# A change to a kernel

A Trainium2 kernel in raw Bass. Each change is traced through the code before it is run; then its result is given, and at the end why.

## The inputs

From the reference program:

~~~python
kernel_name = 'mk_audio_tower_d2_tok_audfeat2048_r4_244dca'
~~~

The reference program's inputs, by name, type and shape:

~~~text
x: float32 [64, 375, 1]
L0_tok_W: float32 [512, 128]
L0_tok_b: float32 [512]
L0_attn_Wq: float32 [512, 512]
L0_attn_Wk: float32 [512, 512]
L0_attn_Wv: float32 [512, 512]
L0_attn_Wp: float32 [512, 512]
L0_ffn_router_w: float32 [512, 16]
L0_ffn_gate_w: float32 [16, 512, 192]
L0_ffn_up_w: float32 [16, 512, 192]
L0_ffn_down_w: float32 [16, 192, 512]
L1_attn_Wq: float32 [512, 512]
L1_attn_Wk: float32 [512, 128]
L1_attn_Wv: float32 [512, 128]
L1_attn_Wo: float32 [512, 512]
L1_ffn_SU_ug: float32 [512]
L1_ffn_SU_dp: float32 [2048]
L1_ffn_Wscale_ug: float32 [4096]
L1_ffn_Wscale_dp: float32 [512]
L1_ffn_W_up: float32 [2048, 512]
L1_ffn_W_gate: float32 [2048, 512]
L1_ffn_W_down: float32 [512, 2048]
~~~

## The kernel

This version passes the check below. Parts that the changes do not touch are left out, as marked.

~~~python
from contextlib import ExitStack
import concourse.bass as bass
from concourse import mybir
F32, F32R, BF16 = mybir.dt.float32, mybir.dt.float32r, mybir.dt.bfloat16
ALU = mybir.AluOpType
ACT = mybir.ActivationFunctionType
AX = mybir.AxisListType.X
P = 128
TILES = 2
TOK = TILES * P
T = 4
C = 512
KC = C // P
H, D = 16, 32
# ... lines 15 to 17 left out
E, F = 16, 192
# ... lines 19 to 21 left out
I = 2048
FC = I // P
FCH = KC * 2 * P
LN_EPS, Q_EPS = 1e-5, 1e-5
MAGIC = 12582912.0
# ... lines 27 to 29 left out
class Order:
    def __init__(self, eng, sem):
        self.eng, self.sem, self.n, self.of = eng, sem, 0, [0] * TILES
    def mark(self, ins, tile=None):
        ins.then_inc(self.sem, 1)
        self.n += 1
        self.of = [self.n if tile in (None, t) else n for t, n in enumerate(self.of)]
    def settle(self, tile=None):
        self.eng.wait_ge(self.sem, self.n if tile is None else self.of[tile])
def tower(nc, patches, tok_w, tok_b, att_w, router, moe_gu, moe_dn, l1_w, vec_cols, ws_dp, ffn_w,
          down_w, consts, out):
    with ExitStack() as ctx:
        def sb(name, shape, dt=F32, scope=ctx):
            return scope.enter_context(nc.sbuf_tensor(f"s_{name}", shape, dt))
        def sem(name):
            return ctx.enter_context(nc.semaphore(name))
        bank = [ctx.enter_context(nc.psum_tensor(f"bank{i}", [P, 512], F32)) for i in range(8)]
# ... lines 47 to 62 left out
        bias = sb("bias", [P, C])
# ... lines 64 to 70 left out
        xt_hi = sb("xt_hi", [P, KC, TOK], F32R)
        xt_lo = sb("xt_lo", [P, KC, TOK], F32R)
# ... lines 73 to 76 left out
        rw_lo = sb("rw_lo", [P, KC, E], F32R)
# ... lines 78 to 82 left out
        vare = sb("vare", [P, TILES])
        fold = bias
        rstd = sb("rstd", [P, TILES])
# ... lines 86 to 92 stand in the diff
        ld_l1, ld_down = sem("ld_l1"), sem("ld_down")
        ld_ffn = [sem(f"ld_ffn{g}") for g in range(4)]
        stored = sem("stored")
        dve_ord, act_ord, pool_ord = sem("dve_ord"), sem("act_ord"), sem("pool_ord")
        con_ready, pool_con = sem("con_ready"), sem("pool_con")
        emb_done, var_ready, rstd_ready = sem("emb_done"), sem("var_ready"), sem("rstd_ready")
        half_ready, sign_done = sem("half_ready"), sem("sign_done")
        abs_done, tot_done, tern_ready = sem("abs_done"), sem("tot_done"), sem("tern_ready")
        qx_ready, qxt_done, qxt_ready, qkv0_done = sem("qx_ready"), sem("qxt_done"), sem("qxt_ready"), sem("qkv0_done")
        kvq_ready, scl_done, krep_done, krep_used = sem("kvq_ready"), sem("scl_done"), sem("krep_done"), sem("krep_used")
        arg_ready, exp_done = sem("arg_ready"), sem("exp_done")
        xn_ready, xnt_done, xt_hi_ready, xt_ready = sem("xn_ready"), sem("xnt_done"), sem("xt_hi_ready"), sem("xt_ready")
        proj_done = sem("proj_done")
        rw_ready, router_t_done, st_copied = sem("rw_ready"), sem("router_t_done"), sem("st_copied")
        router_done, comb_ready, combt_done = sem("router_done"), sem("comb_ready"), sem("combt_done")
        cth_ready, ct_ready = sem("cth_ready"), sem("ct_ready")
        guh_ready, gu_ready, dnh_ready, dn_ready = sem("guh_ready"), sem("gu_ready"), sem("dnh_ready"), sem("dn_ready")
        gu_part, cb_done, dn_done, fold_done = sem("gu_part"), sem("cb_done"), sem("dn_done"), sem("fold_done")
        silu_done, mul_done, h_raw, h_hi, h_ready = sem("silu_done"), sem("mul_done"), sem("h_raw"), sem("h_hi"), sem("h_ready")
        w1h_ready, w1_ready = sem("w1h_ready"), sem("w1_ready")
        qkv1_done, q1_ready, kv1_ready = sem("qkv1_done"), sem("q1_ready"), sem("kv1_ready")
        rep1_done = sem("rep1_done")
        hads_ready, xf_done, xfh_ready, xf_ready = sem("hads_ready"), sem("xf_done"), sem("xfh_ready"), sem("xf_ready")
        fwh_ready, fw_ready, fg_done, fu_done = sem("fwh_ready"), sem("fw_ready"), sem("fg_done"), sem("fu_done")
        fsilu, fglu, fh_hi, fh_ready = sem("fsilu"), sem("fglu"), sem("fh_hi"), sem("fh_ready")
        hd_done, hd_copied, hd_read = sem("hd_done"), sem("hd_copied"), sem("hd_read")
        u_raw, u_hi, u_ready, wdh_ready, wd_ready, down_done = sem("u_raw"), sem("u_hi"), sem("u_ready"), sem("wdh_ready"), sem("wd_ready"), sem("down_done")
        out_ready, pe_wake = sem("out_ready"), sem("pe_wake")
# ... lines 121 to 127 stand in the diff
            B["gu_hi"] = [sb(f"gu_hi{j}", [P, KC, GU], F32R, s) for j in range(2)]
            B["gu_lo"] = [sb(f"gu_lo{j}", [P, KC, GU], F32R, s) for j in range(2)]
            with ExitStack() as s2:
                A["patches"] = sb("patches", [P, TOK], F32, s2)
# ... lines 132 to 134 left out
                A["rep_b"] = sb("rep_b", [P, T, P], BF16, s2)
                A["asum"] = sb("asum", [P, 4, KC], F32, s2)
                A["sw"] = sb("sw", [P, 4], F32, s2)
                A["half"] = sb("half", [P, 4], F32, s2)
                A["xn"] = sb("xn0", [P, TILES, C], F32, s2)
# ... lines 140 to 143 left out
                A["am3"] = sb("am3", [P, TILES, 3, H], F32, s2)
# ... lines 145 to 148 left out
                A["kvq"] = sb("kvq", [P, TILES, 2, C], BF16, s2)
                A["sc"] = sb("sc0", [P, 4, TILES, T, H], F32, s2)
# ... lines 151 to 158 left out
                B["xn"] = sb("xn1", [P, TILES, C], F32, s2)
# ... lines 160 to 164 left out
        with ExitStack() as s:
            L["o_hi"] = sb("o1_hi", [P, KC, C], F32R, s)
            L["o_lo"] = sb("o1_lo", [P, KC, C], F32R, s)
            L["xn"] = sb("xn2", [P, TILES, C], F32, s)
            L["q"] = sb("q1", [P, TILES, C], F32, s)
            L["kv"] = sb("kv1", [P, TILES, 2 * KV * D], F32, s)
            L["prod"] = sb("prod1", [P, TILES, T, C], F32, s)
            L["sc"] = sb("sc1", [P, 4, TILES, T, H], F32, s)
            L["sh"] = sb("sh1", [P, 3, TILES, H], F32, s)
            M["w_hi"] = [sb(f"f_hi{j}", [P, KC, 2 * P], F32R, s) for j in range(2)]
            M["w_lo"] = [sb(f"f_lo{j}", [P, KC, 2 * P], F32R, s) for j in range(2)]
            M["hads"] = sb("hads", [P, 2, KC, P], F32R, s)
        with ExitStack() as s:
            M["silu"] = [sb(f"fs{j}", [P, TOK], F32, s) for j in range(2)]
            M["h"] = [sb(f"fh{j}", [P, TOK], F32, s) for j in range(2)]
            M["h_hi"] = [sb(f"fhh{j}", [P, TOK], F32R, s) for j in range(4)]
            M["h_lo"] = [sb(f"fhl{j}", [P, TOK], F32R, s) for j in range(4)]
            M["a"] = sb("fa", [P, 2, TOK], F32, s)
            M["u"] = sb("u", [P, 4, TOK], F32, s)
# ... lines 184 to 189 stand in the diff
        qkv1_raw = l1_raw[:, 0:KC * QKV1].rearrange("p (k n) -> p k n", k=KC)
        o1_raw = l1_raw[:, KC * QKV1:].rearrange("p (k n) -> p k n", k=KC)
        def moe_gu_raw(e):
            return moe_raw[:, e % 4 * KC * GU:(e % 4 + 1) * KC * GU].rearrange("p (k n) -> p k n", k=KC)
# ... lines 194 to 196 left out
        def ffn_chunk_raw(f):
            return ffn_raw[:, f * FCH:(f + 1) * FCH].rearrange("p (k n) -> p k n", k=KC)
        def rest_half(e):
# ... lines 200 to 205 stand in the diff
            return ap.unsqueeze(2).to_broadcast([P, H, D])
        def over_s(ap):
            return ap.unsqueeze(2).to_broadcast([P, TILES, T, H])
        block = ctx.enter_context(nc.Block())
        def tb(t, n):
            return bank[4 * t + n]
        @block.sync
# ... lines 213 to 219 stand in the diff
            sp.dma_start(cols[:], vec_cols).then_inc(ld_small, 16)
            sp.dma_start(wsdp[:], ws_dp.to_broadcast([P, C])).then_inc(ld_small, 16)
            sp.dma_start(router_raw[:], router).then_inc(ld_small, 16)
            for e in range(2):
                sp.dma_start(moe_gu_raw(e), moe_gu[e]).then_inc(ld_gu[e], 16)
            sp.dma_start(moe_dn_raw(0), moe_dn[0]).then_inc(ld_dn[0], 16)
            for e in range(2, 4):
                sp.dma_start(moe_gu_raw(e), moe_gu[e]).then_inc(ld_gu[e], 16)
            sp.dma_start(moe_dn_raw(1), moe_dn[1]).then_inc(ld_dn[1], 16)
            sp.dma_start(l1_raw[:], l1_w).then_inc(ld_l1, 16)
            sp.wait_ge(tern_ready, 4)
            sp.dma_start(big_raw[:], down_w).then_inc(ld_down, 16)
            for p in range(2, PAIRS):
                for e in (2 * p, 2 * p + 1):
                    sp.wait_ge(gu_ready, e - 3)
                    sp.dma_start(moe_gu_raw(e), moe_gu[e]).then_inc(ld_gu[e % 4], 16)
                sp.wait_ge(dn_ready, p - 1)
                sp.dma_start(moe_dn_raw(p), moe_dn[p]).then_inc(ld_dn[p % 2], 16)
            sp.wait_ge(gu_ready, E)
            sp.wait_ge(dn_ready, PAIRS)
            for g in range(4):
                if g == 2:
                    sp.wait_ge(qkv1_done, 2 * TILES)
                sp.dma_start(ffn_raw[:, 4 * g * FCH:4 * (g + 1) * FCH], ffn_w[g]).then_inc(ld_ffn[g], 16)
            for t in range(TILES):
                sp.wait_ge(out_ready, t + 1)
                sp.dma_start(out[t], h[:, t, :]).then_inc(stored, 16)
            sp.wait_ge(stored, 16 * TILES)
        @block.gpsimd
        def _(pool):
# ... lines 250 to 255 left out
            pool.wait_ge(ld_con, 16)
            pool.tensor_copy(ident_b[:], ident).then_inc(con_ready, 1)
            pool.tensor_copy(A["rep_b"][:], rep_f).then_inc(con_ready, 1)
            pool.tensor_copy(ident_r[:], ident[0:E, 0:E]).then_inc(con_ready, 1)
# ... lines 260 to 263 left out
            for e in range(2):
                pool.wait_ge(guh_ready, e + 1)
                pool.tensor_tensor(B["gu_lo"][e][:], moe_gu_raw(e), B["gu_hi"][e][:].bitcast(F32), ALU.subtract
                                   ).then_inc(gu_ready, 1)
# ... lines 268 to 289 left out
            pool.sem_inc(fold_done, 1)
# ... lines 291 to 295 left out
            pool.wait_ge(ld_small, 48)
# ... lines 297 to 302 left out
            pool.tensor_tensor(L["o_lo"][:], o1_raw, L["o_hi"][:].bitcast(F32), ALU.subtract).then_inc(o1_ready, 1)
            for f in range(2):
                pool.wait_ge(fwh_ready, f + 1)
                pool.tensor_tensor(M["w_lo"][f][:], ffn_chunk_raw(f), M["w_hi"][f][:].bitcast(F32), ALU.subtract
                                   ).then_inc(fw_ready, 1)
            rsqrt(3)
        @block.scalar
        def _(act):
            junk = Order(act, act_ord)
            def abs_sums(m):
# ... lines 313 to 318 left out
                act.sem_inc(abs_done, 1)
# ... lines 320 to 323 left out
            def exp(n, src, dst):
                act.wait_ge(arg_ready, n + 1)
                act.activation(dst, src, ACT.Exp).then_inc(exp_done, 1)
# ... lines 327 to 331 left out
            def gu_high(e):
                act.wait_ge(ld_gu[e % 4], 16 * (e // 4 + 1))
                if e >= 2:
                    act.wait_ge(gu_part, 3 * (e - 1))
                act.copy(B["gu_hi"][e % 2][:], moe_gu_raw(e)).then_inc(guh_ready, 1)
            def sign(m):
                act.wait_ge(half_ready, HALF_AT[m])
                if m >= 2:
                    act.wait_ge(tern_ready, m - 1)
# ... lines 341 to 352 left out
            act.wait_ge(ld_small, 48)
# ... lines 354 to 362 left out
            def gate_silu(e):
                j, up, ga = e % 2, rest_half(e), gate_half(e)
                act.wait_ge(gu_part, 3 * e + 1)
                act.activation(B["silu"][j][:, 0, :], tb(j, 1)[:, 0:TOK], ACT.Silu).then_inc(silu_done, 1)
                act.wait_ge(gu_part, 3 * e + 3)
                act.activation(B["silu"][j][up, 1, :], tb(j, 3)[ga, 0:TOK], ACT.Silu).then_inc(silu_done, 1)
# ... lines 369 to 378 left out
            act.wait_ge(h_ready0, 2)
            act.wait_ge(router_t_done, 1)
            act.copy(B["scores_t"][:], bank[0][0:E, 0:TOK]).then_inc(st_copied, 1)
# ... lines 382 to 393 stand in the diff
                hidden_high(e)
                if 4 <= e < 4 + KC:
                    if e == 4:
# ... lines 397 to 401 left out
            for t in range(TILES):
                act.wait_ge(qkv1_done, 2 * t + 1)
                act.copy(L["kv"][:, t, :], tb(t, 3)[:, 0:2 * KV * D]).then_inc(kv1_ready, 1)
                act.wait_ge(qkv1_done, 2 * t + 2)
                act.activation(L["q"][:, t, :], tb(t, 2)[:], ACT.Copy, scale=float(D) ** -0.5).then_inc(q1_ready, 1)
            act.copy(L["o_hi"][:], o1_raw).then_inc(o1h_ready, 1)
            def f_high(f):
# ... lines 409 to 412 left out
                act.copy(M["w_hi"][f % 2][:], ffn_chunk_raw(f)).then_inc(fwh_ready, 1)
            exp(2, L["sc"][:, 2], L["sc"][:, 3])
            f_high(0)
            f_high(1)
            xt_high(6)
# ... lines 418 to 426 stand in the diff
                    act.wait_ge(fold_done, 1)
                if c >= 4:
                    act.wait_ge(down_done, c - 3)
                act.copy(wd_hi[:, c % 4, :], down_raw[:, c, :]).then_inc(wdh_ready, 1)
            def u_high(g):
# ... lines 432 to 434 left out
                act.copy(M["u_hi"][g % 2][:], M["u"][:]).then_inc(u_hi, 1)
            for f in range(FC):
# ... lines 437 to 445 left out
                act.copy(M["h_hi"][f % 4][:], M["h"][j][:]).then_inc(fh_hi, 1)
                if f % 4 == 2:
# ... lines 448 to 450 left out
                    act.copy(M["a"][:], tb(0, 3)[:].rearrange("p (i n) -> p i n", i=2)).then_inc(hd_copied, 1)
# ... lines 452 to 460 left out
        def _(pe):
            def transposes(n, src, t):
                pe.wait_ge(xn_ready, n + 1)
                for k in range(KC):
                    last = pe.transpose(tb(t, XT_BANK[n // 2])[:, k * P:(k + 1) * P], src[:, t, k * P:(k + 1) * P], ident)
                last.then_inc(xnt_done, 1)
            def split_products(dst, x, w_hi, w_lo, first=True, last=True):
                x_hi, x_lo = x
                pe.matmul(dst, x_hi, w_hi, start=first, stop=False)
                pe.matmul(dst, x_hi, w_lo, start=False, stop=False)
                return pe.matmul(dst, x_lo, w_hi, start=False, stop=last)
            def xt(k, t):
# ... lines 473 to 482 stand in the diff
            def weight_totals(a, b, dst):
                pe.wait_ge(abs_done, b)
                pe.matmul(dst, onesf[:], A["asum"][:, a:b, :], start=True, stop=True).then_inc(tot_done, 1)
            pe.wait_ge(con_ready, 5)
            weight_totals(0, 2, bank[3][:, 0:2 * KC])
            for t in range(TILES):
                pe.wait_ge(qx_ready, t + 1)
                ps = tb(t, 1)[:].bitcast(BF16)
                for k in range(KC):
                    last = pe.transpose(ps[:, k * P:(k + 1) * P], A["qx"][:, t, k * P:(k + 1) * P], ident_b[:])
                last.then_inc(qxt_done, 1)
            weight_totals(2, 3, bank[7][:, 0:KC])
            pe.wait_ge(qxt_ready, 2)
            for m in range(3):
                pe.wait_ge(tern_ready, m + 1)
                for t in range(TILES):
                    for k in range(KC):
                        last = pe.matmul(tb(t, (0, 2, 3)[m])[:], A["qxt"][:, t, k, :], tern[m][:, k, :],
                                         start=(k == 0), stop=(k == KC - 1))
                    last.then_inc(qkv0_done, 1)
            weight_totals(3, 4, bank[5][:, 0:KC])
            pe.wait_ge(kvq_ready, 1)
            for t in range(TILES):
                for s in range(T):
# ... lines 507 to 528 stand in the diff
                    pe.matmul(tb(t, 0)[:], x_hi, A["tern_p"][:, k, :], start=(k == 0), stop=False)
                    last = pe.matmul(tb(t, 0)[:], x_lo, A["tern_p"][:, k, :], start=False, stop=(k == KC - 1))
                last.then_inc(proj_done, 1)
# ... lines 532 to 537 stand in the diff
                last = split_products(bank[0][0:E, 0:TOK], (rw_hi[:, k, :], rw_lo[:, k, :]), xt_hi[:, k, :], xt_lo[:, k, :],
                                      k == 0, k == KC - 1)
            last.then_inc(router_t_done, 1)
            def combine(e):
                dst = tb(e % 2, 2)[:, TOK:2 * TOK]
                one_e = ident_r[:, e:e + 1].to_broadcast([E, P])
                pe.matmul(dst, one_e, B["ct_hi"][:], start=True, stop=False)
                pe.matmul(dst, one_e, B["ct_lo"][:], start=False, stop=True).then_inc(cb_done, 1)
            def gu(e, parts=range(3)):
                j = e % 2
                pe.wait_ge(gu_ready, e + 1)
# ... lines 549 to 551 left out
                for n in parts:
                    dst = tb(j, n + 1)[:, 0:TOK]
                    for k in range(KC):
                        w_hi = B["gu_hi"][j][:, k, n * P:(n + 1) * P]
                        w_lo = B["gu_lo"][j][:, k, n * P:(n + 1) * P]
                        pe.matmul(dst, w_hi, xt_hi[:, k, :], start=(k == 0), stop=False)
                        pe.matmul(dst, w_hi, xt_lo[:, k, :], start=False, stop=False)
                        last = pe.matmul(dst, w_lo, xt_hi[:, k, :], start=False, stop=(k == KC - 1))
                    last.then_inc(gu_part, 1)
                    if n == 1 and e >= 2:
                        combine(e)
            def dn(p):
                q = p % 2
                pe.wait_ge(dn_ready, p + 1)
                for n in range(3):
                    pe.wait_ge(h_ready, 4 * p + (1, 3, 4)[n])
                    for t in range(TILES):
                        x = (B["ht_hi"][q][:, n, t * P:(t + 1) * P], B["ht_lo"][q][:, n, t * P:(t + 1) * P])
                        last = split_products(tb(t, 0)[:], x, B["dn_hi"][:, n, :], B["dn_lo"][:, n, :],
                                              p == 0 and n == 0, p == PAIRS - 1 and n == 2)
                last.then_inc(dn_done, 1)
            gu(0, (0,))
            pe.wait_ge(st_copied, 1)
            for t in range(TILES):
                last = pe.transpose(bank[4][:, t * E:(t + 1) * E], B["scores_t"][:, t * P:(t + 1) * P], ident[0:E, 0:E])
            last.then_inc(router_done, 1)
# ... lines 578 to 580 left out
            for t in range(TILES):
                last = pe.transpose(bank[0][0:E, t * P:(t + 1) * P], B["top"][:, 7, t, :], ident)
            last.then_inc(combt_done, 1)
# ... lines 584 to 590 left out
                dn(p)
                if p + 1 < PAIRS:
                    gu(2 * p + 3)
# ... lines 594 to 599 stand in the diff
                for dst, a, b in ((tb(t, 3)[:, 0:QKV1 - C], C, QKV1), (tb(t, 2)[:], 0, C)):
                    for k in range(KC):
                        last = split_products(dst, xt(k, t), w1_hi[:, k, a:b], w1_lo[:, k, a:b], k == 0, k == KC - 1)
                    last.then_inc(qkv1_done, 1)
                pe.wait_ge(kv1_ready, t + 1)
                for s in range(T):
                    pe.matmul(tb(t, s // 2)[:, s % 2 * 256:s % 2 * 256 + 256], rep_f[:, s, :], L["kv"][:, t, :],
                              start=True, stop=True).then_inc(rep1_done, 1)
# ... lines 608 to 615 stand in the diff
                                          k == 0, k == KC - 1)
                last.then_inc(proj_done, 1)
# ... lines 618 to 623 stand in the diff
                dst = tb(i // 2, 2)[:, i % 2 * TOK:(i % 2 + 1) * TOK]
                for k in range(KC):
# ... lines 626 to 632 stand in the diff
                pe.wait_ge(fw_ready, f + 1)
                if f >= 2:
                    pe.wait_ge(fsilu, f - 1)
                    pe.wait_ge(fglu, f - 1)
                for n, done in ((0, fg_done), (1, fu_done)):
# ... lines 638 to 646 stand in the diff
                if g >= 2:
                    pe.wait_ge(hd_read if g % 2 else hd_copied, g // 2)
                for i in range(2):
                    dst = tb(g % 2, 3)[:, i * TOK:(i + 1) * TOK]
                    for c in range(2):
                        for n, part in enumerate((M["h_hi"], M["h_lo"])):
                            last = pe.matmul(dst, had[:, i * c, :], part[(2 * g + c) % 4][:],
                                             start=(c == 0 and n == 0), stop=(c == 1 and n == 1))
                last.then_inc(hd_done, 1)
# ... lines 656 to 658 left out
            def down(c):
                pe.wait_ge(wd_ready, c + 1)
                pe.wait_ge(u_ready, c // 4 + 1)
                for t in range(TILES):
                    last = down_tile(c, t)
                last.then_inc(down_done, 1)
# ... lines 665 to 673 left out
            for t in range(TILES):
                for c in range(FC - 4, FC):
# ... lines 676 to 678 left out
                    last = down_tile(c, t)
                last.then_inc(down_done, 1)
        @block.vector
        def _(dve):
            o = Order(dve, dve_ord)
            def norm(n, xn):
                if n >= 1:
                    dve.sem_inc(pe_wake, 1)
# ... lines 687 to 693 left out
                dve.tensor_scalar(vare[:], mv[:, :, 1], LN_EPS, None, ALU.add).then_inc(var_ready, 1)
                dve.wait_ge(rstd_ready, n + 1)
                return [dve.tensor_scalar(xn[:, t, :], h[:, t, :], mv[:, t, 0:1], rstd[:, t:t + 1],
                                          ALU.subtract, ALU.mult) for t in range(TILES)]
            def rounded(dst, src):
                return dve.tensor_scalar(dst, src, MAGIC, -MAGIC, ALU.add, ALU.add)
            def xt_low(n):
                t = n % TILES
                dve.wait_ge(xt_hi_ready, n + 1)
# ... lines 703 to 708 stand in the diff
            for t, ins in enumerate(norm(0, A["xn"])):
                o.mark(ins, t)
            am, z = A["amax"], A["z"]
            for t in range(TILES):
                o.settle(t)
                o.mark(dve.tensor_reduce(am[:, 0, t:t + 1], A["xn"][:, t, :], AX, ALU.max, apply_absolute_value=True), t)
            o.settle()
            o.mark(dve.tensor_scalar(am[:, 1, :], am[:, 0, :], Q_EPS, None, ALU.max))
# ... lines 717 to 721 left out
                o.mark(dve.tensor_scalar(z[:, t, :], A["xn"][:, t, :], am[:, 2, t:t + 1], 127.0, ALU.mult, ALU.mult), t)
# ... lines 723 to 726 left out
            def weight_scales(a, b, src):
                sw = A["sw"][:, a:b]
                o.mark(dve.tensor_reduce(sw, src.rearrange("p (m k) -> p m k", k=KC), AX, ALU.add))
                o.settle()
                o.mark(dve.tensor_scalar(sw, sw, 1.0 / (C * C), Q_EPS, ALU.mult, ALU.max))
                o.settle()
                dve.tensor_scalar(A["half"][:, a:b], sw, 0.5, None, ALU.mult).then_inc(half_ready, 1)
            def ternary(m):
                dst = tern[m] if m < 3 else A["tern_p"]
                dve.wait_ge(sign_done, m + 1)
                dve.wait_ge(half_ready, HALF_AT[m])
                dve.scalar_tensor_tensor(dst[:], att_raw[m], A["half"][:, m:m + 1], A["sign"][m % 2][:], ALU.is_gt, ALU.min
                                         ).then_inc(tern_ready, 1)
            dve.wait_ge(tot_done, 1)
# ... lines 741 to 743 left out
            dve.tensor_reduce(A["asum"][:, 2, :], att_raw[2], AX, ALU.add, apply_absolute_value=True).then_inc(abs_done, 1)
            ternary(0)
            dve.wait_ge(tot_done, 2)
# ... lines 747 to 749 left out
            sc, sh, prod = A["sc"], A["sh"], prod0
            am3, g3, f3, c3 = A["am3"], A["g3"], A["f3"], A["c3"]
            o.mark(dve.tensor_tensor(c3[:], A["sw"][:, 0:3].unsqueeze(1).to_broadcast([P, TILES, 3]),
                                     am[:, 3, :].unsqueeze(2).to_broadcast([P, TILES, 3]), ALU.mult))
            for m in range(3):
                for t in range(TILES):
# ... lines 756 to 761 stand in the diff
            o.settle()
            o.mark(dve.tensor_scalar(am3[:], am3[:], Q_EPS, None, ALU.max))
            o.settle()
            o.mark(dve.reciprocal(f3[:], am3[:]))
            dve.tensor_scalar(g3[:], am3[:], 1.0 / 127.0, None, ALU.mult).then_inc(kvq_ready, 1)
# ... lines 767 to 770 left out
            for m in range(3):
                for t in range(TILES):
                    o.settle(t)
                    o.mark(dve.tensor_tensor(heads(z[:, t, :]), heads(tb(t, (0, 2, 3)[m])[:]), over_d(f3[:, t, m, :]),
                                             ALU.mult), t)
                for t in range(TILES):
                    o.settle(t)
                    if m:
                        rounded(A["kvq"][:, t, m - 1, :], z[:, t, :]).then_inc(kvq_ready, 1)
                    else:
# ... lines 781 to 788 stand in the diff
                return ap.rearrange("p t s h -> p t h s")
            def softmax_arg(sc, sh):
                o.settle()
                o.mark(dve.tensor_reduce(sh[:, 0], over_keys(sc[:, 1]), AX, ALU.max))
                o.settle()
                dve.tensor_tensor(sc[:, 2], sc[:, 1], over_s(sh[:, 0]), ALU.subtract).then_inc(arg_ready, 1)
            def softmax_weights(sc, sh):
                o.mark(dve.tensor_reduce(sh[:, 1], over_keys(sc[:, 3]), AX, ALU.add))
                o.settle()
                o.mark(dve.reciprocal(sh[:, 2], sh[:, 1]))
# ... lines 799 to 817 stand in the diff
                for t in range(TILES):
                    dve.wait_ge(krep_done, 2 * s + t + 1)
# ... lines 820 to 826 stand in the diff
            o.mark(dve.tensor_tensor(sc[:, 1], sc[:, 2], over_s(sh[:, 5]), ALU.mult))
            softmax_arg(sc, sh)
            dve.wait_ge(exp_done, 1)
            softmax_weights(sc, sh)
            o.mark(dve.tensor_reduce(sh[:, 3], over_keys(sc[:, 0]), AX, ALU.max))
            o.settle()
            o.mark(dve.tensor_scalar(sh[:, 3], sh[:, 3], Q_EPS, None, ALU.max))
            o.settle()
            o.mark(dve.reciprocal(sh[:, 4], sh[:, 3]))
            o.mark(dve.tensor_scalar(sh[:, 3], sh[:, 3], 1.0 / 127.0, None, ALU.mult))
            o.settle()
            o.mark(dve.tensor_tensor(sc[:, 1], sc[:, 0], over_s(sh[:, 4]), ALU.mult))
            o.settle()
            o.mark(dve.tensor_scalar(sc[:, 1], sc[:, 1], 127.0, MAGIC, ALU.mult, ALU.add))
            o.settle()
            o.mark(dve.scalar_tensor_tensor(sc[:, 0], sc[:, 1], -MAGIC, scl[:, :, :, 1, :], ALU.add, ALU.mult))
# ... lines 843 to 900 stand in the diff
                dve.wait_ge(guh_ready, e + 1)
                dve.tensor_tensor(B["gu_lo"][e % 2][:], moe_gu_raw(e), B["gu_hi"][e % 2][:].bitcast(F32), ALU.subtract
                                  ).then_inc(gu_ready, 1)
# ... lines 904 to 907 left out
            for ins in norm(1, B["xn"]):
                ins.then_inc(xn_ready, 1)
# ... lines 910 to 934 left out
            o.mark(dve.scalar_tensor_tensor(top[:, 6], top[:, 4], -2.0, prob, ALU.mult, ALU.add))
            o.settle()
            pick(top[:, 6], 1)
            o.mark(dve.tensor_tensor(tops[:, 4, :], tops[:, 1, :], tops[:, 2, :], ALU.add))
            o.mark(dve.tensor_tensor(top[:, 5], top[:, 4], top[:, 5], ALU.add))
            o.settle()
            o.mark(dve.reciprocal(tops[:, 5, :], tops[:, 4, :]))
# ... lines 942 to 951 stand in the diff
                dve.wait_ge(silu_done, 2 * e + 1)
                dve.wait_ge(gu_part, 3 * e + 2)
                dve.wait_ge(cb_done, e + 1)
                dve.tensor_tensor(hm[:, 0, :], tb(j, 2)[:, 0:TOK], B["silu"][j][:, 0, :], ALU.mult).then_inc(mul_done, 1)
                dve.wait_ge(silu_done, 2 * e + 2)
                dve.tensor_tensor(hm[half, 1, :], tb(j, 3)[half, 0:TOK], B["silu"][j][half, 1, :], ALU.mult
                                  ).then_inc(mul_done, 1)
# ... lines 959 to 965 stand in the diff
                dve.wait_ge(h_hi, 2 * e + 2)
                dve.tensor_tensor(B["ht_lo"][q][:, j, :], hm[:, 0, :], B["ht_hi"][q][:, j, :].bitcast(F32), ALU.subtract
# ... lines 968 to 971 left out
            for t in range(TILES):
                o.mark(dve.tensor_tensor(h[:, t, :], tb(t, 0)[:], h[:, t, :], ALU.add), t)
            for ins in norm(2, L["xn"]):
                ins.then_inc(xn_ready, 1)
# ... lines 976 to 979 left out
            def rep(t, s, part):
                at = s % 2 * 256 + part * KV * D
                return tb(t, s // 2)[:, at:at + KV * D].rearrange("p (g d) -> p g d", g=KV) \
                    .unsqueeze(2).to_broadcast([P, KV, GRP, D])
            def over_tiles(ap):
                return ap.unsqueeze(1).to_broadcast([P, TILES, T, H])
            sc, sh, prod = L["sc"], L["sh"], L["prod"]
            for t in range(TILES):
                dve.wait_ge(q1_ready, t + 1)
# ... lines 989 to 995 stand in the diff
            softmax_arg(sc, sh)
            dve.wait_ge(exp_done, 3)
            softmax_weights(sc, sh)
            for t in range(TILES):
# ... lines 1000 to 1009 stand in the diff
                o.mark(dve.tensor_tensor(h[:, t, :], tb(t, 3)[:], h[:, t, :], ALU.add), t)
            dve.wait_ge(xn_ready, 8)
            for ins in norm(3, M["xn"]):
                ins.then_inc(xn_ready, 1)
            dve.wait_ge(ld_small, 48)
            o.mark(dve.scalar_tensor_tensor(wsu_c, wsu_c, float(I) ** -0.5, sudp_c, ALU.mult, ALU.mult))
            xt_low(8)
# ... lines 1017 to 1024 stand in the diff
                dve.wait_ge(fwh_ready, f + 1)
                dve.tensor_tensor(M["w_lo"][f % 2][:], ffn_chunk_raw(f), M["w_hi"][f % 2][:].bitcast(F32), ALU.subtract
                                  ).then_inc(fw_ready, 1)
            def quad(g):
# ... lines 1029 to 1033 left out
                dve.tensor_tensor(M["u"][:, 0:2, :], M["a"][:], odd, ALU.add).then_inc(hd_read, 1)
                dve.tensor_tensor(M["u"][:, 2:4, :], M["a"][:], odd, ALU.subtract).then_inc(u_raw, 1)
# ... lines 1036 to 1066 left out
            for t in range(TILES):
# ... lines 1068 to 1071 left out
                dve.tensor_tensor(h[:, t, :], y, h[:, t, :], ALU.add).then_inc(out_ready, 1)
# ... lines 1073 to 1130 left out
~~~

## The check

Each version is built for the chip and then run in the instruction-level simulator with its race detector on. The run must end, and the outputs must be finite and agree with the reference within bounds. A version can fail by a data race, a semaphore race, a deadlock, NaN or inf, wrong values, a read of memory that it has not written, or a refusal by the build. The simulator fills memory that was never written with NaN and refuses most reads of bytes that still belong to an earlier tile.

## Change 1, to the kernel above

~~~diff
--- before.py
+++ after.py
@@ -86,7 +86,7 @@
         router_raw = sb("router_raw", [P, KC, E])
         neg_half = sb("neg_half", [P, TILES])
         onesf = sb("onesf", [P, P])
-        ld_in, ld_con, ld_small = sem("ld_in"), sem("ld_con"), sem("ld_small")
+        ld_in, ld_bias, ld_con, ld_small = sem("ld_in"), sem("ld_bias"), sem("ld_con"), sem("ld_small")
         ld_att = [sem(f"ld_att{m}") for m in range(4)]
         ld_gu = [sem(f"ld_gu{s}") for s in range(4)]
         ld_dn = [sem(f"ld_dn{s}") for s in range(2)]
@@ -121,7 +121,7 @@
         h_ready0, rw_hi_ready, proj_read = sem("h_ready0"), sem("rw_hi_ready"), sem("proj_read")
         o1h_ready, o1_ready = sem("o1h_ready"), sem("o1_ready")
         XT_BANK = (1, 1, 1, 2, 1)
-        WARM = (18, 16, 16, 14, 14)
+        WARM, FILL = (18, 13, 34, 18, 16), 7
         HALF_AT = (1, 1, 2, 3)
         A, B, L, M = {}, {}, {}, {}
         with ExitStack() as s:
@@ -184,6 +184,8 @@
             M["u_hi"] = [sb(f"u_hi{j}", [P, 4, TOK], F32R, s) for j in range(2)]
             with ExitStack() as s2:
                 M["xn"] = sb("xn3", [P, TILES, C], F32, s2)
+                M["xf_hi"] = sb("xf_hi", [P, KC, TOK], F32R, s2)
+                M["xf_lo"] = sb("xf_lo", [P, KC, TOK], F32R, s2)
             M["u_lo"] = [sb(f"u_lo{j}", [P, 4, TOK], F32R, s) for j in range(2)]
         att_raw = [big_raw[:, m * KC * C:(m + 1) * KC * C].rearrange("p (k n) -> p k n", k=KC) for m in range(4)]
         down_raw = big_raw[:, :].rearrange("p (f n) -> p f n", f=FC)
@@ -200,6 +202,8 @@
             return slice(64 * (e % 2), 64 * (e % 2) + 64)
         def gate_half(e):
             return slice(64 - 64 * (e % 2), 128 - 64 * (e % 2))
+        def rep_count(n, t):
+            return TILES * n + t + 1 if n < T else TILES * T + T * t + n - T + 1
         def heads(ap):
             return ap.rearrange("p (h d) -> p h d", h=H)
         def over_d(ap):
@@ -213,7 +217,7 @@
         def _(sp):
             sp.dma_start(A["patches"][:], patches).then_inc(ld_in, 16)
             sp.dma_start(A["tok_w"][:], tok_w).then_inc(ld_in, 16)
-            sp.dma_start(bias[:], tok_b.to_broadcast([P, C])).then_inc(ld_in, 16)
+            sp.dma_start(bias[:], tok_b.to_broadcast([P, C])).then_inc(ld_bias, 16)
             sp.dma_start(con[:], consts).then_inc(ld_con, 16)
             for m in range(4):
                 sp.dma_start(big_raw[:, m * KC * C:(m + 1) * KC * C], att_w[m]).then_inc(ld_att[m], 16)
@@ -382,12 +386,13 @@
             exp(1, B["top"][:, 0], B["top"][:, 1])
             dn_high(0)
             gate_silu(0)
+            gu_high(2)
             act.wait_ge(combt_done, 1)
             act.copy(B["ct_hi"][:], bank[0][0:E, 0:TOK]).then_inc(cth_ready, 1)
             for e in range(E):
                 if e >= 1:
                     gate_silu(e)
-                if e + 2 < E:
+                if 0 < e < E - 2:
                     gu_high(e + 2)
                 if e % 2 == 0 and e > 0:
                     dn_high(e // 2)
@@ -418,9 +423,9 @@
             xt_high(7)
             xt_high(8)
             xt_high(9)
-            act.wait_ge(xf_done, 1)
             for n in range(2):
-                act.activation(xt_hi[:, 2 * n:2 * n + 2, :], tb(n, 2)[:].rearrange("p (k n) -> p k n", k=2),
+                act.wait_ge(xf_done, n + 1)
+                act.activation(M["xf_hi"][:, 2 * n:2 * n + 2, :], tb(n, 2)[:].rearrange("p (k n) -> p k n", k=2),
                                ACT.Copy, scale=float(C) ** -0.5).then_inc(xfh_ready, 1)
             def wd_high(c):
                 if c == 0:
@@ -473,10 +478,12 @@
                 return xt_hi[:, k, t * P:(t + 1) * P], xt_lo[:, k, t * P:(t + 1) * P]
             def warm_up(n, spare_bank, count):
                 pe.wait_ge(pe_wake, n)
+                keep_warm(spare_bank, count)
+            def keep_warm(spare_bank, count):
                 for _ in range(count):
                     pe.matmul(spare_bank[:, 0:TOK], had[:, 0, :], had[:].rearrange("p i n -> p (i n)"),
                               start=True, stop=True)
-            pe.wait_ge(ld_in, 48)
+            pe.wait_ge(ld_in, 32)
             for t in range(TILES):
                 pe.matmul(tb(t, 0)[:], A["patches"][:, t * P:(t + 1) * P], A["tok_w"][:], start=True, stop=True
                           ).then_inc(emb_done, 1)
@@ -507,22 +514,29 @@
                     at = (t * T + s) * 2 * H
                     last = pe.matmul(bank[1][:, at:at + 2 * H], rep_f[:, s, :], A["g3"][:, t, 1:3, :], start=True, stop=True)
             last.then_inc(scl_done, 1)
-            for n in range(2 * T):
+            def repeat(n, t):
+                if n == 0:
+                    pe.wait_ge(kvq_ready, 2 + t)
+                if n == 2:
+                    pe.wait_ge(kvq_ready, 4 + t)
+                if n >= 3:
+                    pe.wait_ge(krep_used, rep_count(n - 3, t))
+                pe.matmul(tb(t, (0, 2, 3)[n % 3])[:], A["rep_b"][:, n % T, :], A["kvq"][:, t, n // T, :],
+                          start=True, stop=True).then_inc(krep_done, 1)
+            for n in range(T):
                 for t in range(TILES):
-                    if n == 0:
-                        pe.wait_ge(kvq_ready, 2 + t)
-                    if n == 2:
-                        pe.wait_ge(kvq_ready, 4 + t)
-                    if n >= 3:
-                        pe.wait_ge(krep_used, 2 * (n - 3) + t + 1)
-                    pe.matmul(tb(t, (0, 2, 3)[n % 3])[:], A["rep_b"][:, n % T, :], A["kvq"][:, t, n // T, :],
-                              start=True, stop=True).then_inc(krep_done, 1)
+                    repeat(n, t)
+            for t in range(TILES):
+                for n in range(T, 2 * T - t):
+                    repeat(n, t)
             pe.wait_ge(con_ready, 6)
             warm_up(1, bank[3], WARM[0])
             for t in range(TILES):
                 transposes(t, A["xn"], t)
-            pe.wait_ge(tern_ready, 4)
-            for t in range(TILES):
+                if t == 0:
+                    repeat(2 * T - 1, 1)
+                keep_warm(bank[3], FILL)
+                pe.wait_ge(tern_ready, 4)
                 pe.wait_ge(xt_ready, t + 1)
                 for k in range(KC):
                     x_hi, x_lo = xt(k, t)
@@ -532,6 +546,7 @@
             warm_up(2, bank[3], WARM[1])
             for t in range(TILES):
                 transposes(2 + t, B["xn"], t)
+            keep_warm(bank[3], FILL)
             pe.wait_ge(rw_ready, 1)
             pe.wait_ge(xt_ready, 4)
             for k in range(KC):
@@ -594,6 +609,7 @@
             warm_up(3, bank[3], WARM[2])
             for t in range(TILES):
                 transposes(4 + t, L["xn"], t)
+            keep_warm(bank[3], FILL)
             pe.wait_ge(w1_ready, KC)
             for t in range(TILES):
                 pe.wait_ge(xt_ready, 5 + t)
@@ -608,8 +624,8 @@
             warm_up(4, bank[3], WARM[3])
             for t in range(TILES):
                 transposes(6 + t, L["xn"], t)
-            pe.wait_ge(o1_ready, 1)
-            for t in range(TILES):
+                keep_warm(tb(t, 3), FILL)
+                pe.wait_ge(o1_ready, 1)
                 pe.wait_ge(xt_ready, 7 + t)
                 for k in range(KC):
                     last = split_products(tb(t, 3)[:], xt(k, t), L["o_hi"][:, k, :], L["o_lo"][:, k, :],
@@ -618,6 +634,7 @@
             warm_up(5, bank[0], WARM[4])
             for t in range(TILES):
                 transposes(8 + t, M["xn"], t)
+            keep_warm(bank[0], FILL)
             pe.wait_ge(hads_ready, 2 * KC)
             pe.wait_ge(xt_ready, 10)
             for i in range(KC):
@@ -626,7 +643,8 @@
                     sign = bin(i & k).count("1") % 2
                     pe.matmul(dst, M["hads"][:, sign, k, :], xt_hi[:, k, :], start=(k == 0), stop=False)
                     last = pe.matmul(dst, M["hads"][:, sign, k, :], xt_lo[:, k, :], start=False, stop=(k == KC - 1))
-            last.then_inc(xf_done, 1)
+                if i % 2 == 1:
+                    last.then_inc(xf_done, 1)
             pe.wait_ge(xf_ready, 2)
             def ffn_gu(f):
                 j = f % 2
@@ -638,9 +656,9 @@
                     dst = tb(j, n)[:, 0:TOK]
                     for k in range(KC):
                         w_hi, w_lo = (M[w][j][:, k, n * P:(n + 1) * P] for w in ("w_hi", "w_lo"))
-                        pe.matmul(dst, w_hi, xt_hi[:, k, :], start=(k == 0), stop=False)
-                        pe.matmul(dst, w_hi, xt_lo[:, k, :], start=False, stop=False)
-                        last = pe.matmul(dst, w_lo, xt_hi[:, k, :], start=False, stop=(k == KC - 1))
+                        pe.matmul(dst, w_hi, M["xf_hi"][:, k, :], start=(k == 0), stop=False)
+                        pe.matmul(dst, w_hi, M["xf_lo"][:, k, :], start=False, stop=False)
+                        last = pe.matmul(dst, w_lo, M["xf_hi"][:, k, :], start=False, stop=(k == KC - 1))
                     last.then_inc(done, 1)
             def rotate(g):
                 pe.wait_ge(fh_ready, 2 * g + 2)
@@ -703,6 +721,7 @@
                 dve.tensor_tensor(xt_lo[:, :, t * P:(t + 1) * P],
                                   tb(t, XT_BANK[n // 2])[:].rearrange("p (k n) -> p k n", k=KC),
                                   xt_hi[:, :, t * P:(t + 1) * P].bitcast(F32), ALU.subtract).then_inc(xt_ready, 1)
+            dve.wait_ge(ld_bias, 16)
             for t in range(TILES):
                 dve.wait_ge(emb_done, t + 1)
                 o.mark(dve.tensor_tensor(h[:, t, :], tb(t, 0)[:], bias[:], ALU.add), t)
@@ -756,6 +775,8 @@
                     dve.wait_ge(qkv0_done, 2 * m + t + 1)
                     o.mark(dve.tensor_reduce(am3[:, t, m, :], heads(tb(t, (0, 2, 3)[m])[:]), AX, ALU.max,
                                              apply_absolute_value=True))
+            dve.wait_ge(tot_done, 3)
+            weight_scales(3, 4, bank[5][:, 0:KC])
             o.settle()
             c3b = c3[:].unsqueeze(3).to_broadcast([P, TILES, 3, H])
             o.mark(dve.tensor_tensor(am3[:], am3[:], c3b, ALU.mult))
@@ -781,8 +802,6 @@
                         o.mark(rounded(A["qq"][:, t, :], z[:, t, :]), t)
                 if m:
                     dve.wait_ge(kvq_ready, 2 * m + 1)
-            dve.wait_ge(tot_done, 3)
-            weight_scales(3, 4, bank[5][:, 0:KC])
             o.mark(dve.tensor_scalar(sh[:, 5], g3[:, :, 0, :], float(D) ** -0.5, None, ALU.mult))
             ternary(3)
             def over_keys(ap):
@@ -799,19 +818,14 @@
                 o.settle()
                 o.mark(dve.tensor_tensor(sc[:, 0], sc[:, 3], over_s(sh[:, 2]), ALU.mult))
                 o.settle()
-            def sum_dots(sc, prod):
-                for t in range(TILES):
-                    o.settle(t)
-                    o.mark(dve.tensor_reduce(sc[:, 0, t], prod[:, t].rearrange("p s (h d) -> p s h d", h=H),
-                                             AX, ALU.add), t)
-                o.settle()
-            def sum_values(prod, dst):
-                for t in range(TILES):
-                    o.settle(t)
-                    o.mark(dve.tensor_tensor(prod[:, t, 0:2, :], prod[:, t, 0:2, :], prod[:, t, 2:4, :], ALU.add), t)
-                for t in range(TILES):
-                    o.settle(t)
-                    yield t, dve.tensor_tensor(dst[:, t, :], prod[:, t, 0, :], prod[:, t, 1, :], ALU.add)
+            def sum_dots(sc, prod, t):
+                o.settle(t)
+                o.mark(dve.tensor_reduce(sc[:, 0, t], prod[:, t].rearrange("p s (h d) -> p s h d", h=H), AX, ALU.add), t)
+            def sum_values(prod, dst, t):
+                o.settle(t)
+                o.mark(dve.tensor_tensor(prod[:, t, 0:2, :], prod[:, t, 0:2, :], prod[:, t, 2:4, :], ALU.add), t)
+                o.settle(t)
+                return dve.tensor_tensor(dst[:, t, :], prod[:, t, 0, :], prod[:, t, 1, :], ALU.add)
             scl = bank[1][:, 0:TILES * T * 2 * H].rearrange("p (t s m h) -> p t s m h", t=TILES, s=T, m=2)
             o.settle()
             for s in range(T):
@@ -820,7 +834,9 @@
                     dve.tensor_tensor(prod[:, t, s, :], tb(t, (0, 2, 3)[s % 3])[:], A["qq"][:, t, :], ALU.mult
                                       ).then_inc(krep_used, 1)
             dve.wait_ge(krep_used, 2 * T)
-            sum_dots(sc, prod)
+            for t in range(TILES):
+                sum_dots(sc, prod, t)
+            o.settle()
             dve.wait_ge(scl_done, 1)
             o.mark(dve.tensor_tensor(sc[:, 2], sc[:, 0], scl[:, :, :, 0, :], ALU.mult))
             o.settle()
@@ -843,58 +859,55 @@
             o.settle()
             o.mark(dve.tensor_tensor(sc[:, 3], sc[:, 0], over_s(sh[:, 3]), ALU.mult))
             o.settle()
-            for s in range(T):
-                for t in range(TILES):
-                    dve.wait_ge(krep_done, 2 * (T + s) + t + 1)
+            y = A["xn"]
+            for t in range(TILES):
+                for s in range(T):
+                    dve.wait_ge(krep_done, rep_count(T + s, t))
                     dve.tensor_tensor(heads(prod[:, t, s, :]), heads(tb(t, (0, 2, 3)[(T + s) % 3])[:]),
                                       over_d(sc[:, 3, t, s, :]), ALU.mult).then_inc(krep_used, 1)
-            dve.wait_ge(krep_used, 4 * T)
-            y = A["xn"]
-            for t, ins in sum_values(prod, y):
-                o.mark(ins, t)
-            dve.sem_inc(pe_wake, 1)
-            for t in range(TILES):
-                o.settle(t)
-                o.mark(dve.tensor_reduce(am3[:, t, 0, :], heads(y[:, t, :]), AX, ALU.max, apply_absolute_value=True), t)
-            o.settle()
-            o.mark(dve.tensor_scalar(am3[:, :, 0, :], am3[:, :, 0, :], Q_EPS, None, ALU.max))
-            o.settle()
-            o.mark(dve.reciprocal(am3[:, :, 1, :], am3[:, :, 0, :]))
-            o.mark(dve.tensor_scalar(am3[:, :, 2, :], am3[:, :, 0, :], 1.0 / 127.0, None, ALU.mult))
-            o.settle()
-            o.mark(dve.tensor_scalar(am3[:, :, 1, :], am3[:, :, 1, :], 127.0, None, ALU.mult))
-            for t in range(TILES):
-                o.settle(t)
-                o.mark(dve.tensor_tensor(heads(z[:, t, :]), heads(y[:, t, :]), over_d(am3[:, t, 1, :]), ALU.mult), t)
-            for t in range(TILES):
+                dve.wait_ge(krep_used, rep_count(2 * T - 1, t))
+                if t == 1:
+                    xt_low(0)
+                o.mark(sum_values(prod, y, t), t)
+                a = am3[:, t]
+                o.settle(t)
+                o.mark(dve.tensor_reduce(a[:, 0, :], heads(y[:, t, :]), AX, ALU.max, apply_absolute_value=True), t)
+                o.settle(t)
+                if t == 0:
+                    dve.sem_inc(pe_wake, 1)
+                o.mark(dve.tensor_scalar(a[:, 0, :], a[:, 0, :], Q_EPS, None, ALU.max), t)
+                o.settle(t)
+                o.mark(dve.reciprocal(a[:, 1, :], a[:, 0, :]), t)
+                o.mark(dve.tensor_scalar(a[:, 2, :], a[:, 0, :], 1.0 / 127.0, None, ALU.mult), t)
+                o.settle(t)
+                o.mark(dve.tensor_scalar(a[:, 1, :], a[:, 1, :], 127.0, None, ALU.mult), t)
+                o.settle(t)
+                o.mark(dve.tensor_tensor(heads(z[:, t, :]), heads(y[:, t, :]), over_d(a[:, 1, :]), ALU.mult), t)
                 o.settle(t)
                 o.mark(rounded(z[:, t, :], z[:, t, :]), t)
-            for t in range(TILES):
-                o.settle(t)
-                dve.tensor_tensor(heads(y[:, t, :]), heads(z[:, t, :]), over_d(am3[:, t, 2, :]), ALU.mult
+                o.settle(t)
+                dve.tensor_tensor(heads(y[:, t, :]), heads(z[:, t, :]), over_d(a[:, 2, :]), ALU.mult
                                   ).then_inc(xn_ready, 1)
-            for t in range(TILES):
-                xt_low(t)
             sw = A["sw"][:, 3:4]
             for t in range(TILES):
+                m = am[:, :, t:t + 1]
                 dve.wait_ge(proj_done, t + 1)
-                o.mark(dve.tensor_reduce(am[:, 0, t:t + 1], tb(t, 0)[:], AX, ALU.max, apply_absolute_value=True), t)
-            o.settle()
-            o.mark(dve.tensor_scalar(am[:, 1, :], am[:, 0, :], sw, Q_EPS, ALU.mult, ALU.max))
-            o.settle()
-            o.mark(dve.reciprocal(am[:, 2, :], am[:, 1, :]))
-            o.mark(dve.tensor_scalar(am[:, 3, :], am[:, 1, :], 1.0 / 127.0, None, ALU.mult))
-            o.settle()
-            o.mark(dve.tensor_scalar(am[:, 2, :], am[:, 2, :], 127.0, sw, ALU.mult, ALU.mult))
-            for t in range(TILES):
-                o.settle(t)
-                o.mark(dve.tensor_scalar(z[:, t, :], tb(t, 0)[:], am[:, 2, t:t + 1], MAGIC, ALU.mult, ALU.add), t)
-            for t in range(TILES):
+                o.mark(dve.tensor_reduce(m[:, 0], tb(t, 0)[:], AX, ALU.max, apply_absolute_value=True), t)
+                if t == 0:
+                    xt_low(1)
+                o.settle(t)
+                o.mark(dve.tensor_scalar(m[:, 1], m[:, 0], sw, Q_EPS, ALU.mult, ALU.max), t)
+                o.settle(t)
+                o.mark(dve.reciprocal(m[:, 2], m[:, 1]), t)
+                o.mark(dve.tensor_scalar(m[:, 3], m[:, 1], 1.0 / 127.0, None, ALU.mult), t)
+                o.settle(t)
+                o.mark(dve.tensor_scalar(m[:, 2], m[:, 2], 127.0, sw, ALU.mult, ALU.mult), t)
+                o.settle(t)
+                o.mark(dve.tensor_scalar(z[:, t, :], tb(t, 0)[:], m[:, 2], MAGIC, ALU.mult, ALU.add), t)
                 o.settle(t)
                 o.mark(dve.tensor_scalar(z[:, t, :], z[:, t, :], -MAGIC, None, ALU.add), t)
-            for t in range(TILES):
-                o.settle(t)
-                dve.scalar_tensor_tensor(h[:, t, :], z[:, t, :], am[:, 3, t:t + 1], h[:, t, :], ALU.mult, ALU.add
+                o.settle(t)
+                dve.scalar_tensor_tensor(h[:, t, :], z[:, t, :], m[:, 3], h[:, t, :], ALU.mult, ALU.add
                                          ).then_inc(h_ready0, 1)
             dve.wait_ge(h_ready0, 2)
             def gu_low(e):
@@ -942,10 +955,11 @@
             o.mark(dve.tensor_tensor(top[:, 6], prob, top[:, 5], ALU.mult))
             o.settle()
             dve.tensor_tensor(top[:, 7], top[:, 6], over_e(tops[:, 5, :]), ALU.mult).then_inc(comb_ready, 1)
+            dve.wait_ge(gu_ready, 2)
+            gu_low(2)
             dve.wait_ge(cth_ready, 1)
             dve.tensor_tensor(B["ct_lo"][:], bank[0][0:E, 0:TOK], B["ct_hi"][:].bitcast(F32), ALU.subtract
                               ).then_inc(ct_ready, 1)
-            dve.wait_ge(gu_ready, 2)
             for e in range(E):
                 j, q, half = e % 2, e // 2 % 2, rest_half(e)
                 hm, cb = B["hm"][j], tb(j, 2)[:, TOK:2 * TOK]
@@ -959,7 +973,7 @@
                 dve.wait_ge(mul_done, 2 * e + 2)
                 dve.tensor_tensor(hm[:, 0, :], cb, hm[:, 0, :], ALU.mult).then_inc(h_raw, 1)
                 dve.tensor_tensor(hm[half, 1, :], cb[half, :], hm[half, 1, :], ALU.mult).then_inc(h_raw, 1)
-                if e + 2 < E:
+                if 0 < e < E - 2:
                     gu_low(e + 2)
                 if j == 0:
                     dn_low(e // 2)
@@ -989,7 +1003,8 @@
                 for s in range(T):
                     dve.wait_ge(rep1_done, T * t + s // 2 * 2 + 2)
                     o.mark(dve.tensor_tensor(grouped(prod[:, t, s, :]), rep(t, s, 0), grouped(L["q"][:, t, :]), ALU.mult), t)
-            sum_dots(sc, prod)
+                sum_dots(sc, prod, t)
+            o.settle()
             o.mark(dve.tensor_tensor(sc[:, 2], sc[:, 0], over_tiles(mask), ALU.mult))
             o.settle()
             o.mark(dve.tensor_tensor(sc[:, 1], sc[:, 2], over_tiles(mneg), ALU.add))
@@ -1000,10 +1015,12 @@
                 for s in range(T):
                     w = sc[:, 0, t, s, :].rearrange("p (g r) -> p g r", g=KV).unsqueeze(3).to_broadcast([P, KV, GRP, D])
                     o.mark(dve.tensor_tensor(grouped(prod[:, t, s, :]), rep(t, s, 1), w, ALU.mult), t)
-            dve.sem_inc(pe_wake, 1)
-            for t, ins in sum_values(prod, L["xn"]):
-                ins.then_inc(xn_ready, 1)
-            xt_low(6)
+                    if t == 0 and s == 0:
+                        o.settle(t)
+                        dve.sem_inc(pe_wake, 1)
+                if t == 1:
+                    xt_low(6)
+                sum_values(prod, L["xn"], t).then_inc(xn_ready, 1)
             xt_low(7)
             for t in range(TILES):
                 dve.wait_ge(proj_done, 3 + t)
@@ -1017,8 +1034,8 @@
             xt_low(9)
             for n in range(2):
                 dve.wait_ge(xfh_ready, n + 1)
-                dve.scalar_tensor_tensor(xt_lo[:, 2 * n:2 * n + 2, :], tb(n, 2)[:].rearrange("p (k n) -> p k n", k=2),
-                                         float(C) ** -0.5, xt_hi[:, 2 * n:2 * n + 2, :].bitcast(F32),
+                dve.scalar_tensor_tensor(M["xf_lo"][:, 2 * n:2 * n + 2, :], tb(n, 2)[:].rearrange("p (k n) -> p k n", k=2),
+                                         float(C) ** -0.5, M["xf_hi"][:, 2 * n:2 * n + 2, :].bitcast(F32),
                                          ALU.mult, ALU.subtract).then_inc(xf_ready, 1)
             dve.wait_ge(fw_ready, 2)
             def f_low(f):
~~~

### Trace

1. Hunks in order.
- New semaphore `ld_bias`; the bias DMA moves to it, PE's `ld_in` wait becomes 32, and DVE adds `wait_ge(ld_bias, 16)`.
- `WARM` gets new counts, and `FILL` = 7 with `keep_warm` writes columns 0:256 of banks 3, 7 and 0.
- New `M["xf_hi"]`, `M["xf_lo"]`, both [P, 4, 256] F32R, are placed in scope `s2` beside `M["xn"]`.
- `rep_count` and `repeat` reorder the value-side repeats by tile.
- `gu_high(2)` and `gu_low(2)` move ahead of the expert loop.
- `xf_done` counts 2. ACT and DVE fill xf_hi and xf_lo, and `ffn_gu` reads them.
- Layer 0 attention and projection and layer 1 attention run per tile. `weight_scales(3, 4)` moves up.

2. Input loads. PE needs patches and tok_w: two DMAs on `ld_in`, 32 in all, the full count. Bias is read only by the DVE add, behind `dve.wait_ge(ld_bias, 16)`. Closed.

3. `weight_scales(3,4)` moved up. Can `tot_done` 3 wait on something DVE has yet to do? PE issues `weight_totals(3, 4, bank[5])` before `pe.wait_ge(kvq_ready, 1)`, so DVE's later kvq increment is not needed. ACT's place for abs_sums(3) is left out. The removed settle before `sh[:, 5]` leaves the read of g3; `dve.wait_ge(kvq_ready, 2 * m + 1)` with m = 2 waits for 5, past g3's increment 1. That closes it.

4. Repeat counts. DVE's first phase increments `krep_used` as 2s+t+1, up to 8. Its second phase gives 9..12 for tile 0 and 13..16 for tile 1.
- rep_count(1,0)=3 guards n=4, t=0 in bank 2.
- rep_count(3,0)=7 guards n=6, and rep_count(4,0)=9 guards n=7.
- For t=1: 4, 6, 8 and, for the delayed n=7, rep_count(4,1)=13.
- PE's `krep_done` runs 9..12, then 13..15, then 16 after `transposes(0)`.
- DVE waits with the same numbers.

Is there a cycle? PE's transposes(0) need xn_ready 1, which DVE gives in its t=0 pass before it needs krep_done 16. No cycle.

5. Layer 0 banks. The warm matmuls write bank 3 after pe_wake 1. Tile 0's n=5 result there was read at s=1, and `dve.wait_ge(krep_used, rep_count(2 * T - 1, t))` (12) precedes the wake. Transposes(0) writes bank 1, where scl lay; its last reader was marked and settled before the value phase. Projection t=0 uses bank 0, whose n=6 result is read. Tile 1's n=7 goes to bank 6, while transposes(1) and projection 1 use banks 5 and 4. The bank accesses are ordered.

6. Layer 0 DVE chain. `a = am3[:, t]` and `m = am[:, :, t:t+1]` are tile slices. Each dependent step has a settle between it and its producer. `xt_low(0)` at t=1 comes after `krep_done` 16 is consumed, and its transposes need only xn_ready 1. `xt_low(1)` follows proj_done 1; PE then waits `xt_ready` 2 for tile 1. Nothing blocks here.

7. Expert pre-stage. `gu_high(2)` overwrites gu_hi[0] and waits gu_part 3. `gate_silu(0)` just before it already waited for 3, so no new block arises. `gu_low(2)` waits guh_ready 3, which implies gu_part 3, and follows `gu_ready` 2. The loop then covers e = 1..13, that is experts 3..15. The counts stay complete.

8. Layer 1. pe_wake 4 is raised once, at t=0, s=0. The wake total is 1 + norm + norm + 1 + norm = 5. Bank 3 held kv columns, read by ACT before kv1_ready. `keep_warm(tb(1, 3))` writes bank 7, whose kv copy is equally past. DVE's xt_low(6) needs xn_ready 7, incremented by sum_values for t=0. DVE reads banks 4 and 5 while PE uses banks 2 and 3. Clean.

9. Rotation. With `xf_done` after i=1 and i=3, ACT reads bank 2 while PE writes bank 6: different banks. ACT reads only after its increment. `xf_ready` 2 precedes `ffn_gu`.

10. Where do xf_hi and xf_lo live? Offsets within the second M scope, per partition:
- silu 2 KiB, h 2, h_hi 4, h_lo 4, a 2, u 4, u_hi 8: 26 KiB.
- s2 opens: xn at 26–30, xf_hi at 30–34, xf_lo at 34–38. s2 closes.
- `M["u_lo"]`, two tiles of 4×256×4 = 4 KiB, is allocated after the close: u_lo[0] at 26–30, u_lo[1] at 30–34.

So u_lo[0] shares bytes with xn, and u_lo[1] shares them with xf_hi. At entry, the space is in L's `prod` (L: 8+8+4+4+2 = 26, then prod 26–42); prod's last read precedes xn_ready 8, so first writes are safe.

11. Is xf_hi dead when u_lo[1] is written? `ffn_gu(f)` reads `M["xf_hi"][:, k, :]` for every f in 0..15. The u buffers alternate: `M["u_hi"][g % 2]` for quads g = 0..3, and `down(c)` waits `u_ready, c // 4 + 1`. The u_lo writing line is left out, but two buffers over four quads put quad 1 in u_lo[1].

When does that write occur? Quad 1 covers f = 4..7. `rotate(5)` (f = 10, 11) waits hd_read 2, quad 1's read of `M["a"]`, and the single `M["u"]` must be split before quad 2 refills it. The h_hi and h_lo slots recur every 4 chunks, so quad 1 cannot wait until all 16 chunks are computed. The write falls near f = 8..12.

12. Does any wait order ffn_gu's reads against it? PE's waits in `ffn_gu` are `fw_ready, f + 1`, `fsilu, f - 1` and `fglu, f - 1`; they let PE run one or two chunks ahead of DVE. For the write to be safe it would have to wait for fg_done/fu_done 16, but later chunks themselves depend on quad 1 being consumed. Some ffn_gu reads of xf_hi therefore overlap the write with nothing between them, and chunks later still read u_lo values as activations. In the earlier version ffn_gu read xt_hi, outside these scopes.

13. xf_lo at 34–38 KiB lies past u_lo[1]; nothing allocated after `s2` closes covers it.

14. Weighing. The reordered attention, banks and counts hold. The fault is the aliasing of `xf_hi` with `u_lo[1]`: a vector-side write unordered with TensorE reads of the same bytes. The race detector would be expected to name it first; on a chip the later chunks would give wrong values. The forecast is a data race in the feed-forward phase.

Verdict before the run: it fails with a data race (chance of passing: 6 in 100).

### Result

The version failed with a data race.

~~~text
RaceCondition: Single-core race (core 0)
WRITE(s_u_lo1) without proper synchronization with prior op READ(s_xf_hi) which is PE instruction #1450, but this WRITE is only synchronized with PE instructions through #1429.
Prior Instruction I-2325 :  PE Matmult out=[dt.float32@bank1_set:[[512, 128], [1, 256]]] in=[dt.float32r@s_xf_hi_set:[[1024, 128], [1, 256]], dt.float32r@s_f_lo0_set+128:[[1024, 128], [1, 128]]] start_tensor_calc=False stop_tensor_calc=False tile_size=(128, 128) tile_position=(0, 0) 
Current Instruction I-3374 : DVE TensorTensor wait:S[u_hi]>=2 out=[dt.float32r@s_u_lo1_set:[[1024, 128], [1, 1024]]] in=[dt.float32@s_u_set:[[1024, 128], [1, 1024]], dt.float32@s_u_hi1_set:[[1024, 128], [1, 1024]]] op=AluOpType.subtract  update:S[u_ready]++1
~~~

## Trying a fix

Steps 10 to 12 found it. `s_u_lo1` is quad 1's write (`u_hi` >= 2), synchronized through PE #1429; #1450 reads `s_xf_hi` with `s_f_lo0`, an even chunk's up half. A repair must give xf_hi bytes apart from u_lo while staying below `f_hi0`.

~~~diff
--- before.py
+++ after.py
@@ -185,7 +185,7 @@
             with ExitStack() as s2:
                 M["xn"] = sb("xn3", [P, TILES, C], F32, s2)
-                M["xf_hi"] = sb("xf_hi", [P, KC, TOK], F32R, s2)
-                M["xf_lo"] = sb("xf_lo", [P, KC, TOK], F32R, s2)
             M["u_lo"] = [sb(f"u_lo{j}", [P, 4, TOK], F32R, s) for j in range(2)]
+            M["xf_hi"] = sb("xf_hi", [P, KC, TOK], F32R, s)
+            M["xf_lo"] = sb("xf_lo", [P, KC, TOK], F32R, s)
         att_raw = [big_raw[:, m * KC * C:(m + 1) * KC * C].rearrange("p (k n) -> p k n", k=KC) for m in range(4)]
         down_raw = big_raw[:, :].rearrange("p (f n) -> p f n", f=FC)
~~~

Now u_lo takes 26 to 34 KiB and xf_hi and xf_lo take 34 to 42, so no feed-forward buffer shares their bytes. Below them lies only `prod1`, 26 to 42, whose last reads precede `xn_ready` 8 and so both first writes. The scope ends at 42 KiB, under `sc1` and the live `f_hi` and `f_lo` from about 44.4. The risk left is a later fault that the race hid. Chance of passing: 90 in 100.

The patched version passed the check.

The run confirms the new placement under the checker; it was not run on a chip. The patch cures the fault and adds no wait. "lies only `prod1`" is false: `A` and `B` buffers of an earlier scope used this region too, before `prod1`. "while staying below `f_hi0`" is no must: one of the two tiles could stand after `hads` in the preceding scope, which no run tested.

## Why change 1 failed

The code's allocation scopes decide the case: once a buffer's scope has closed, a later allocation can land on its bytes, and, where the buffer is the one used first, the first write of one that does must be ordered after the buffer's last read. If that order cannot hold, the two need separate bytes. In the kernel before the change, `ffn_gu` read `xt_hi` and `xt_lo`, which lie outside these scopes. By the code a chip can be harmed too: a matmul that reads `xf_hi` after the write takes residuals as activations.

The trace in hindsight. The forecast was right. Step 10 decided it with the byte layout, and step 11 with the quad count; recounted, both hold, and `rotate(5)` does wait for `hd_read` 2. The message settles the doubt left in steps 11 and 12, where the `u_lo` writing line and the loop order are left out of the print and the window "near f = 8..12" was an estimate. The wrong values named as a later effect in step 14 were not run. The patched version shows the reordered attention, banks and counts of steps 3 to 9 clean under the checker.

To carry over. When a change redirects long-lived reads to a new buffer in a nested allocation scope, add up the bytes of what is allocated after that scope closes, and compare the buffer's last read, across the whole loop, with the first write of whatever lands on it.
